# A change to a kernel

A Trainium2 kernel in raw Bass. Each change is traced through the code before it is run; then its result is given, and at the end why.

## The inputs

From the reference program:

~~~python
kernel_name = 'mk_adj_resnorm_d2_adj_r2_647af6'
_drawn_inputs = setup_inputs
def setup_inputs(seed: int=0):
    np.random.seed(seed)
    _w = jnp.asarray
    def _rec_inputs():
        import jax
        import jax.numpy as jnp
        _gk = jax.random.key(seed)
        x = -0.000929 + 1 * jax.random.normal(jax.random.fold_in(_gk, 1), (4096, 128), jnp.float32)
        _a = jax.random.bernoulli(jax.random.fold_in(_gk, 2), 0.00390625, (4096, 4096))
        adj = _a.astype(jnp.int32)
        return (x, adj)
    x, adj = _rec_inputs()
    def _L0_gnn_setup():
        import jax, jax.numpy as jnp
        import numpy as np
        from jax import lax
        N = 4096
        D = 128
        CHUNK = 128
        key = jax.random.key(seed)
        k1, k2 = jax.random.split(key)
        x = jax.random.normal(k1, (N, D), dtype=jnp.float32)
        adj = jax.random.randint(k2, (N, N), 0, 2, dtype=jnp.int32)
        return {'x': x, 'adj': adj}
    _L0_gnn_all = _L0_gnn_setup()
    _L0_gnn_in = {k: v for k, v in _L0_gnn_all.items() if k in ()}
    del _L0_gnn_all
    def _L1_gnn_setup():
        import jax, jax.numpy as jnp
        import numpy as np
        N = 4096
        IN = 128
        OUT = 128
        THR = 0.0001
        ALPHA = 0.2
        NEG = -1000000000.0
        key = jax.random.key(seed)
        k1, k2, k3, k4 = jax.random.split(key, 4)
        inp = jax.random.normal(k1, (N, IN), jnp.float32)
        W = jax.random.normal(k2, (IN, OUT), jnp.float32) * (1.414 * np.sqrt(2.0 / (IN + OUT)))
        a = jax.random.normal(k3, (2 * OUT, 1), jnp.float32) * (1.414 * np.sqrt(2.0 / (2 * OUT + 1)))
        adj = jax.random.randint(k4, (N, N), 0, 2, jnp.int32)
        return {'input': inp, 'W': W, 'a': a, 'adj': adj, 'M': N}
    _L1_gnn_all = _L1_gnn_setup()
    _L1_gnn_in = {k: v for k, v in _L1_gnn_all.items() if k in ('W', 'a')}
    del _L1_gnn_all
    return {'x': x, 'adj': adj, 'L1_gnn_W': _L1_gnn_in['W'], 'L1_gnn_a': _L1_gnn_in['a']}
def setup_inputs(seed=0):
    import zlib
    import numpy as np
    out = dict(_drawn_inputs(seed))
    spreads = {}
    factors = {}
    for name, (base, spread) in spreads.items():
        noise = np.random.default_rng([zlib.crc32(name.encode()), seed]).standard_normal(out[name].shape)
        drawn = base * np.exp(spread * noise) if base else spread * noise
        out[name] = jnp.asarray(drawn.astype(out[name].dtype))
    for name, factor in factors.items():
        out[name] = (out[name] * factor).astype(out[name].dtype)
    return out
~~~

## The kernel

This version passes the check below. Parts that the changes do not touch are left out, as marked.

~~~python
from contextlib import ExitStack
import concourse.bass as bass
import concourse.mybir as mybir
ALU = mybir.AluOpType
ACT = mybir.ActivationFunctionType
AX = mybir.AxisListType
F32, BF16, I32, U32 = mybir.dt.float32, mybir.dt.bfloat16, mybir.dt.int32, mybir.dt.uint32
FP8 = mybir.dt.float8e4
P = 128
N = 4096
D = 128
TILES = N // P
GT = 4
GROUPS = TILES // GT
ROWS = GT * P
SEG = 128
SEGS = N // SEG
PAIRS = SEGS // 2
NONE = SEG - 1
QUARTERS = 4
QUARTER = SEGS // QUARTERS
QPAIRS = QUARTER // 2
# ... lines 23 to 36 stand in the diff
BLOCKS = 10
COUNT, REST, PICKS = BLOCKS, BLOCKS + 1, BLOCKS + 2
CODES = BLOCKS + 3
CODE_UNIT = 512.0
# ... lines 41 to 44 left out
DIRECT = 5
EXTRA = 10
SLOTS = DIRECT + EXTRA
ABSENT = -(2.0 ** 64)
HCOLS = D + 5
ZCOL, TCOL, DCOL, VCOL, SCOL = D, D + 1, D + 2, D + 3, D + 4
HPAD = HCOLS + 1
GATE_COL, LEAST_COL, ROW_COL = ZCOL, TCOL, HCOLS
EPS, THR, ALPHA, NEG = 1e-5, 1e-4, 0.2, -1e9
MARGIN = 1.01
STEEP = 3.0
# ... lines 56 to 59 left out
CHUNKS = N // CHUNK
DENSE_MAX_STEPS = 6
DENSE_ATTEND_STEPS = 20
CHUNK_STEPS = 2
# ... lines 64 to 70 stand in the diff
    for g in range(GROUPS):
        for u in range(PAIRS):
            order.append(("select", g, u))
            for what, at, later in LATE:
# ... lines 75 to 82 left out
    return order + [(what, of, 0) for what, of in TAIL]
FILL = {use: i for i, use in enumerate(fills())}
TAIL_START = len(FILL) - len(TAIL)
# ... lines 86 to 88 left out
    def __call__(self, instruction, passed=None):
# ... lines 90 to 99 left out
    def mark(self, instruction):
        self.n += 1
        instruction.then_inc(self.sem, 1)
        return self.n
    def after(self, n):
        self.eng.wait_ge(self.sem, n)
def build(nc, x, adj, W, a, out, adjT, x1_all, h_all, d_all, v_all):
    with ExitStack() as ctx:
# ... lines 108 to 115 left out
        before = sb("before", [P, P])
# ... lines 117 to 123 left out
        code_row = sb("code_row", [P, SEGS, CODES], BF16)
# ... lines 125 to 143 left out
        acc = sb("acc", [P, 2, ROWS])
# ... lines 145 to 167 left out
        C = sb("C", [P, GT, P])
        CT = sb("CT", [P, ROWS])
        G = sb("G", [P, 32, D])
        extra_max = sb("extra_max", [P, D])
        gmax = sb("gmax", [P, GT, D])
        own = sb("own", [P, GT, D])
        y = sb("y", [P, GT, D])
# ... lines 175 to 178 left out
        x1w = sb("x1w", [P, GT, D])
        x1T = sb("x1T", [P, N])
        h_seg = sb("h_seg", [P, SEGS, HPAD])
# ... lines 182 to 187 left out
        cols = sb("cols", [P, 6])
        r_col = sb("r_col", [P, SEGS])
        minus1 = sb("minus1", [P, 1])
        zero1 = sb("zero1", [P, 1])
        rho2 = sb("rho2", [P, 2, ROWS])
        zt = sb("zt", [P, GT, 2])
# ... lines 194 to 203 left out
        rf_col = sb("rf_col", [P, SEGS])
# ... lines 205 to 212 left out
        at = at_home[:, 0:SEGS * ROWS // 4].bitcast(FP8).rearrange("p (s i) -> p s i", i=ROWS)
        at_flat = at_home[:, 0:SEGS * ROWS // 2]
        at_end = SEGS * ROWS // 4
        codes2 = at_home[:, at_end:at_end + GT * SEGS * CODES].rearrange("p (t s c) -> p t s c", t=GT, s=SEGS)
        codes_of = [codes2, codes]
        h_f = at_home[:, at_end:at_end + SEGS * (D + 2)].rearrange("p (s c) -> p s c", s=SEGS)
        adj_flat = adj_in[:, :, :, :].rearrange("p q t n -> p (q t n)").bitcast(F32)
        at_ring = [at[:, k * PART:(k + 1) * PART, :] for k in range(5)]
# ... lines 221 to 227 stand in the diff
        y4 = G[:, 12:16, :]
        x1in = G[:, 16:24, :].rearrange("p (b t) d -> p b t d", b=2)
        out4 = G[:, 24:32, :].rearrange("p (b t) d -> p b t d", b=2)
        ex_adj = adj_flat[:, N + N // 2:2 * N].bitcast(BF16)
        ex_one = adj_flat[:, 0:N].rearrange("p (s e) -> p s e", e=P)
        ex_rise = x_flat[:, 0:N].rearrange("p (s e) -> p s e", e=P)
        ex_rho = rho2[:, 0, 0:P]
        ex_inv = rho2[:, 0, P:2 * P]
        ex_x1 = gmax[:, 0, :]
        info = gmax[:, :, :].rearrange("p t d -> p (t d)")[:, D:D + HPAD]
# ... lines 238 to 244 left out
        h_flat = h_seg[:, :, :].rearrange("p s c -> p (s c)")[:, 0:N]
        d_chunks = [G_flat, h_flat]
        h_rows = h_flat.rearrange("p (t d) -> p t d", d=D)
# ... lines 248 to 257 left out
        psR = ps("psR", [P, 2, 512])
        psS = ps("psS", [P, 2, 1024])
        psC = ps("psC", [P, 512])
        psA = ps("psA", [P, 512])
        psT = psS[:, :, 512:1024]
        turn_home = psA[:, :].bitcast(BF16).rearrange("p (s i) -> p s i", s=2)
# ... lines 264 to 270 stand in the diff
        weights_loaded = sem("weights_loaded")
        w_aug_ready = sem("w_aug_ready")
        x_blank = sem("x_blank")
        x_loaded = [sem("x_first"), sem("x_loaded")]
# ... lines 275 to 293 left out
        dve_step = sem("dve_step")
# ... lines 295 to 314 left out
        relu_ready = sem("relu_ready")
# ... lines 316 to 319 left out
        u_ready = sem("u_ready")
# ... lines 321 to 415 left out
        def _(sp):
# ... lines 417 to 428 left out
            def load_x(i, s0, s1):
                sp.dma_start(xs[0:96, s0:s1, :], x_s[0:96, s0:s1]).then_inc(x_loaded[i], 16)
                sp.wait_ge(x_blank, i + 1)
                sp.dma_start(xs[96:112, s0:s1, :], x_s[96:112, s0:s1]).then_inc(x_loaded[i], 16)
                sp.dma_start(xs[112:NONE, s0:s1, :], x_s[112:NONE, s0:s1]).then_inc(x_loaded[i], 16)
            load_x(0, 0, QUARTER)
            sp.wait_ge(adj_first, 16)
            load_x(1, QUARTER, SEGS)
            sp.dma_start(w_aug[:, 0:D], W).then_inc(weights_loaded, 16)
            with nc.allow_non_contiguous_dma("two columns of 128"):
                sp.dma_start(a3[:, 0:1], a[D:2 * D, :]).then_inc(weights_loaded, 16)
                sp.dma_start(a3[:, 2:3], a[0:D, :]).then_inc(weights_loaded, 16)
# ... lines 441 to 448 left out
            def load_at(i):
                g, k = ORDER[i]
                s0, s1 = PARTS[k]
# ... lines 452 to 457 left out
                sp.dma_start(at_ring[i % RING][:, 0:s1 - s0, :], adjT[g][:, s0:s1, :]).then_inc(at_loaded[i % RING], 16)
            def load_x1(g):
                if g >= 2:
                    sp.wait_ge(x1_used, g - 1)
                sp.dma_start(x1in[:, g % 2, :, :], x1_g[g]).then_inc(x1_loaded[g % 2], 16)
# ... lines 463 to 465 left out
            for i in range(len(ORDER) + STEPS_AFTER):
                if i < len(ORDER):
                    load_at(i)
                if i == 4:
                    store_x1(GROUPS - 3)
                if i == 10:
# ... lines 472 to 480 stand in the diff
                    load_x1(1)
# ... lines 482 to 489 stand in the diff
                    sp.dma_start(d_x, x_t[t]).then_inc(d_tile_loaded, 16)
                    with sp.Fori(0, CHUNKS // 2) as c:
                        for b in range(2):
                            sp.wait_ge(d_chunk_used, t * CHUNKS + c * 2 + b + 1)
# ... lines 494 to 519 left out
        def _(pool):
# ... lines 521 to 537 left out
            pool.iota(seg16[:, :, :], [[16, SEGS], [0, BLOCKS]], base=0, channel_multiplier=0,
# ... lines 539 to 565 left out
            def gather_extra(g, ks):
                wait_taken(pool, "index", g + 1)
# ... lines 568 to 604 left out
        def _(act):
# ... lines 606 to 611 left out
            def split(k, i):
                s0, s1 = k * QUARTER, (k + 1) * QUARTER
# ... lines 614 to 617 left out
                nc.scalar.copy(x_split[:, i, s0:s1, :], xs[:, s0:s1, :]).then_inc((split_high, split_mid, split_low)[i], 1)
# ... lines 619 to 627 left out
            def heat(g, s):
                n = g * SEGS + s
# ... lines 630 to 632 left out
                nc.scalar.activation(hot[:, n % 4, :], psR[:, n % 2, :], ACT.Relu, bias=is_none[:, :]).then_inc(hot_ready, 1)
            def copy_codes(q):
# ... lines 635 to 638 left out
                nc.scalar.copy(codes_of[g % 2][:, :, k * QUARTER:(k + 1) * QUARTER, :].rearrange("p t s c -> p t (s c)"),
                               psC[:, 0:GT * QUARTER * CODES].rearrange("p (t c) -> p t c", t=GT)).then_inc(codes_copied, 1)
            def copy_turns(g):
                b = wait_fill(act, ("turns", g, 0))
                places, rows = regions(("turns", g, 0))
                if g - 2 < GROUPS:
                    last = nc.scalar.copy(CT[:, :], places)
                if g - 3 >= 0:
                    last = nc.scalar.copy(x1T[:, (g - 3) * ROWS:(g - 2) * ROWS], rows)
                last.then_inc(free[b], 1)
# ... lines 649 to 651 left out
            def save_heads(g):
                b = wait_fill(act, ("heads", g + 3, 0))
                for i, bank in enumerate(regions(("heads", g + 3, 0))):
                    save = nc.scalar.copy(h_seg[:, g * GT + 2 * i:g * GT + 2 * i + 2, 0:HCOLS],
                                          bank[:, 0:2 * HPAD].rearrange("p (t c) -> p t c", c=HPAD)[:, :, 0:HCOLS])
# ... lines 657 to 665 left out
            def scales(n):
                s0, s1 = BATCHES[n]
                wait_taken(act, "heads", GROUPS - 1 + n)
                nc.scalar.activation(r_col[:, s0:s1], h_seg[:, s0:s1, DCOL], ACT.Exp, bias=cols[:, 0:1], scale=1.0 - ALPHA
                                     ).then_inc(cols_ready, 1)
                nc.scalar.activation(h_f[:, s0:s1, ZCOL], h_seg[:, s0:s1, DCOL], ACT.Exp, bias=cols[:, 1:2], scale=ALPHA
                                     ).then_inc(cols_ready, 1)
                nc.scalar.activation(h_f[:, s0:s1, TCOL], h_seg[:, s0:s1, DCOL], ACT.Exp, bias=cols[:, 2:3],
                                     scale=ALPHA - STEEP).then_inc(cols_ready, 1)
            def spread_rho(g):
                if g < BEGUN:
                    b = wait_fill(act, ("spread", g, 0))
# ... lines 678 to 686 stand in the diff
                home = wbuf[i % WEIGHTS_AHEAD]
                if i >= WEIGHTS_AHEAD:
                    act.wait_ge(w_used, i - WEIGHTS_AHEAD + 1)
                elif i == 0:
                    act.wait_ge(turned, GROUPS * PAIRS)
                elif i == 2:
                    wait_fill(act, ("select", GROUPS - 1, PAIRS - 1))
                if k == 0:
                    if g < BEGUN:
                        wait_taken(act, "spread", g)
                    else:
                        act.wait_ge(rho_ready, g - BEGUN + 1)
# ... lines 699 to 705 stand in the diff
                    heat(g, 2 * u)
                    heat(g, 2 * u + 1)
                    if g == 0 and u < 12 and u % 4 < 3:
                        if u == 0:
# ... lines 710 to 723 left out
                    if g == GROUPS - 1 and u == 11:
                        act.wait_ge(shift_ready, 1)
                        scales(0)
                        spread_rho(0)
                    if g == GROUPS - 1 and u == 13:
                        spread_rho(1)
# ... lines 730 to 732 left out
            def logs(g):
                act.wait_ge(zt_ready, g + 1)
                nc.scalar.activation(lnzt[:, :, :], zt[:, :, :], ACT.Ln, bias=zero1[:, :]).then_inc(lnzt_ready, 1)
            def uexp(g):
                act.wait_ge(neg_ready, g + 1)
                nc.scalar.activation(e4, e4, ACT.Exp, bias=zero1[:, :]).then_inc(uexp_ready, 1)
# ... lines 739 to 741 left out
            for i in range(len(ORDER) + STEPS_AFTER):
                if i < len(ORDER):
# ... lines 744 to 746 left out
                if i == 2:
                    save_heads(GROUPS - 3)
                    scales(1)
                if i == 6:
# ... lines 751 to 769 stand in the diff
                        uexp(g)
                    if i == ENDS[g] + 2:
                        deviation1(g)
            act.wait_ge(ex_spread, 1)
            nc.scalar.copy(ex_inv, psS[:, 0, 0:P])
            nc.scalar.activation(ex_rho, psS[:, 0, P:2 * P], ACT.Exp, bias=cols[:, 3:4], scale=1.0 - ALPHA
# ... lines 776 to 778 left out
            for c in range(1, QUARTERS):
                for s in range(c * QUARTER, (c + 1) * QUARTER):
                    nc.scalar.mul(ex_one[:, s, :], ex_inv, h_f[:, s, ZCOL:ZCOL + 1])
                    last = nc.scalar.mul(ex_rise[:, s, :], ex_rho, rf_col[:, s:s + 1])
                last.then_inc(ex_rho_ready, 1)
            act.wait_ge(ex_neg_ready, 1)
            nc.scalar.activation(e4[:, 0, :], e4[:, 0, :], ACT.Exp, bias=zero1[:, :]).then_inc(ex_uexp_ready, 1)
            act.wait_ge(ex_var_ready, 1)
            nc.scalar.sqrt(std[:, 0:1], mv[:, 0, 1:2]).then_inc(ex_std_ready, 1)
            def dense():
                with act.Fori(0, TILES) as t:
# ... lines 790 to 792 left out
                    nc.scalar.copy(d_x1T, psT[:, 0, 0:P]).then_inc(d_x1T_copied, 1)
                    act.wait_ge(d_h_ready, t + 1)
                    nc.scalar.copy(d_hh, psR[:, 0, 0:D])
                    nc.scalar.copy(s_all[:, bass.ds(t, 1)], psR[:, 0, SCOL:SCOL + 1])
                    nc.scalar.copy(d_h[:, 0:1], psR[:, 0, DCOL:DCOL + 1])
                    nc.scalar.activation(sgn, psR[:, 0, VCOL:VCOL + 1], ACT.Sign).then_inc(act_step, 1)
                    act.wait_ge(act_step, t + 1)
                    nc.scalar.square(d_h[:, 1:2], sgn).then_inc(d_h_saved, 1)
                with act.Fori(0, TILES) as t:
                    act.wait_ge(e_logits_ready, t + 1)
                    nc.scalar.activation(d_p, d_z, ACT.Exp, bias=nmx, accum_out=zs).then_inc(e_exp_ready, 1)
                    for c in range(TILES):
                        act.wait_ge(e_turned, TILES * t + c + 1)
                        nc.scalar.copy(d_wT[c % 2], psT[:, 0, 0:P]).then_inc(e_turn_copied, 1)
                    act.wait_ge(e_neg_ready, t + 1)
                    nc.scalar.activation(d_uexp, d_uneg, ACT.Exp).then_inc(e_uexp_ready, 1)
# ... lines 809 to 815 left out
        def _(pe):
            def turn(p):
# ... lines 818 to 827 left out
                for i in range(2):
                    at_col = (2 * u + i - k * QUARTER) * SEG
                    for t in range(GT):
                        mm = nc.tensor.transpose(turn_home[:, i, t * P:(t + 1) * P], adj_in[:, k, t, at_col:at_col + SEG],
                                                 ident_bf[:, :])
                mm.then_inc(turned, 1)
# ... lines 834 to 848 left out
            def select(g, s):
# ... lines 850 to 855 left out
                for k in range(3):
                    mm = nc.tensor.matmul(psS[:, b, s % 2 * ROWS:(s % 2 + 1) * ROWS], x_split[:, k, s, :], hot[:, n % 4, :],
                                          start=(k == 0), stop=(k == 2))
                if s % 2:
                    mm.then_inc(filled[b], 1)
            def code(g, s):
# ... lines 862 to 869 left out
                for t in range(GT):
                    mm = nc.tensor.matmul(code_home[:, t, j, :], hot[:, n % 4, t * P:(t + 1) * P], taken_book[:, :],
                                          start=False, stop=False, skip_group_check=True)
                mm.then_inc(hot_used, 1)
                for t in range(GT):
                    mm = nc.tensor.matmul(code_home[:, t, j, :], at[:, s, t * P:(t + 1) * P], codebook[:, :],
                                          start=False, stop=True, skip_group_check=True)
                if j == QUARTER - 1:
                    mm.then_inc(coded, 1)
# ... lines 879 to 885 left out
            def route(g, bank):
                pe.wait_ge(extra_ready, g + 1)
                wait_taken(pe, "turns", g + 2)
                return nc.tensor.matmul(bank, extra_max[:, :], CT[:, :], start=True, stop=True)
            def extra_idx(g, bank):
                pe.wait_ge(placed, g + 1)
                for t in range(GT):
                    mm = nc.tensor.matmul(bank[:, 0:EXTRA], C[:, t, :], listed[:, g % 2, t, DIRECT:SLOTS],
                                          start=(t == 0), stop=(t == GT - 1))
                return mm
            def acc_turn(g, bank):
                wait_taken(pe, "route", g + 2)
                for t in range(GT):
                    mm = nc.tensor.transpose(bank[:, t * P:(t + 1) * P], accm[:, g % 2, t * P:(t + 1) * P], ident[:, :])
                return mm
            def turned_place(g, bank):
                for t in range(GT):
                    mm = nc.tensor.transpose(bank[:, t * P:(t + 1) * P], C[:, t, :], ident[:, :])
                return mm
            def x1_turn(g, bank):
                pe.wait_ge(x1_ready, g + 1)
                for t in range(GT):
                    mm = nc.tensor.transpose(bank[:, t * P:(t + 1) * P], x1w[:, t, :], ident[:, :])
                return mm
            def late(what, g):
                b = claim((what, g, 0))
                one, two = regions((what, g, 0))
                if what == "turns":
                    if g - 2 < GROUPS:
                        mm = turned_place(g - 2, one)
                    if g - 3 >= 0:
                        mm = x1_turn(g - 3, two)
                if what == "route":
                    if g - 1 < GROUPS:
                        mm = prefix(g - 1, two)
                    if 0 <= g - 2 < GROUPS:
                        mm = route(g - 2, one)
                if what == "index":
                    if g - 1 < GROUPS:
                        mm = extra_idx(g - 1, two)
                    if 0 <= g - 2 < GROUPS:
                        mm = acc_turn(g - 2, one)
                mm.then_inc(filled[b], 1)
            def heads(g):
                b = claim(("heads", g + 3, 0))
                banks = regions(("heads", g + 3, 0))
                wait_taken(pe, "turns", g + 3)
                if g == 0:
                    wait_taken(pe, "weight_sums", 0)
                for t in range(GT):
                    mm = nc.tensor.matmul(banks[t // 2][:, t % 2 * HPAD:t % 2 * HPAD + HCOLS],
                                          x1T[:, (g * GT + t) * P:(g * GT + t + 1) * P], w_aug[:, :], start=True, stop=True)
                mm.then_inc(filled[b], 1)
# ... lines 939 to 949 left out
            def spread_s(g):
                if g < BEGUN:
                    b = claim(("spread", g, 0))
                    if g == 0:
                        pe.wait_ge(w_aug_ready, 1)
                    to_ps, done = regions(("spread", g, 0))[0], filled[b]
                else:
                    if g == BEGUN:
                        wait_taken(pe, "range", 0)
                    else:
                        pe.wait_ge(rho_ready, g - BEGUN)
                    to_ps, done = psS[:, 0, 0:ROWS], s_spread
                nc.tensor.matmul(to_ps, ws_rep[:, :], x1T[:, g * ROWS:(g + 1) * ROWS], start=True, stop=True).then_inc(done, 1)
            def turned_weights():
                b = claim(("turned_weights", 0, 0))
                pe.wait_ge(weights_loaded, 48)
                nc.tensor.transpose(psS[:, b, 0:P], w_aug[:, 0:D], ident[:, :]).then_inc(filled[b], 1)
# ... lines 967 to 975 left out
            for g in range(GROUPS):
                for u in range(PAIRS):
                    n = g * SEGS + 2 * u
# ... lines 979 to 985 left out
                    if u == 2 and g >= 2:
                        late("turns", g)
                    if u == 4 and g >= 3:
                        heads(g - 3)
                    if u == 13 and g >= 1:
                        late("route", g)
                    if u == 14 and g >= 1:
                        late("index", g)
# ... lines 994 to 999 left out
                    if g == GROUPS - 1 and u == 10:
                        spread_s(0)
                    if g == GROUPS - 1 and u == 12:
                        spread_s(1)
            def weigh(i):
                g, k = ORDER[i]
                s0, s1 = PARTS[k]
                home = wbuf[i % WEIGHTS_AHEAD]
                if k == 0:
                    if g == 0:
                        pe.wait_ge(hot_ready, GROUPS * SEGS)
                    elif g == 1:
                        for last in (TAIL_START - 2, TAIL_START - 1):
                            pe.wait_ge(free[last % 2], last // 2 + 1)
# ... lines 1014 to 1030 stand in the diff
                if g:
                    pe.wait_ge(suspects_taken, 2 * g)
                else:
                    wait_taken(pe, "range", 0)
                nc.tensor.matmul(psS[:, 1, 0:GT + 1], two_ones[:, :], suspect[:, 0:GT + 1], start=True, stop=False)
                for t in range(GT - 1):
                    nc.tensor.matmul(psS[:, 1, t + 2:GT + 1], two_ones[:, :],
                                     suspect[:, t + 1:t + 2].to_broadcast([P, GT - 1 - t]),
                                     start=False, stop=False, skip_group_check=True)
                mm = nc.tensor.matmul(psS[:, 1, 0:GT + 1], before_bf[:, :], suspect[:, 1:GT + 2], start=False, stop=True)
                mm.then_inc(suspects_counted, 1)
            def list_suspects(g):
                pe.wait_ge(suspects_placed, g + 1)
                pe.wait_ge(suspects_taken, 2 * g + 1)
                for t in range(GT):
                    mm = nc.tensor.matmul(psS[:, 1, 8:8 + HPAD], C[:, t, :], h_seg[:, g * GT + t, 0:HPAD],
                                          start=(t == 0), stop=(t == GT - 1))
                mm.then_inc(suspects_listed, 1)
            late("turns", GROUPS)
            for i in range(len(ORDER) + STEPS_AFTER):
                if i < len(ORDER):
                    weigh(i)
                if i == 0:
                    heads(GROUPS - 3)
                if i == 2:
                    late("route", GROUPS)
                if i == 3:
# ... lines 1058 to 1078 stand in the diff
                        spread_s(g)
                    if i == ENDS[g] + 2:
                        count_suspects(g)
                    if i == ENDS[g] + 4:
# ... lines 1083 to 1086 left out
            pe.wait_ge(u_ready, GROUPS)
            def ex_turn(c):
                pe.wait_ge(ex_loaded[c], 16)
                for s in range(QUARTER):
                    mm = nc.tensor.transpose(ex_turn_home[c][:, s, :], ex_adj[:, (c * QUARTER + s) * SEG:
                                                                            (c * QUARTER + s + 1) * SEG], ident_bf[:, :])
                mm.then_inc(ex_turned, 1)
            def ex_weigh(c):
                pe.wait_ge(ex_w_ready, c + 1)
                for s in range(c * QUARTER, (c + 1) * QUARTER):
                    mm = nc.tensor.matmul(psR[:, 0, 0:D], ex_rise[:, s, :], h_seg[:, s, 0:D], start=(s == 0),
                                          stop=(s == SEGS - 1))
                if c == QUARTERS - 1:
                    mm.then_inc(ex_summed, 1)
# ... lines 1101 to 1109 left out
            nc.tensor.matmul(psC[:, 0:4], ones[:, :], flag_cols[:, :], start=True, stop=True).then_inc(flag_spread, 1)
            def dense():
                with pe.Fori(0, TILES) as t:
                    pe.wait_ge(d_x1_ready, t + 1)
                    nc.tensor.transpose(psT[:, 0, 0:P], d_x1, ident[:, :]).then_inc(d_x1_turned, 1)
                    pe.wait_ge(d_x1T_copied, t + 1)
                    nc.tensor.matmul(psR[:, 0, 0:HCOLS], d_x1T, w_aug[:, :], start=True, stop=True
# ... lines 1117 to 1119 left out
                with pe.Fori(0, TILES) as t:
                    pe.wait_ge(e_weights_ready, t + 1)
                    for c in range(TILES):
                        pe.wait_ge(e_turn_copied, TILES * t + c + 1)
                        nc.tensor.transpose(psT[:, 0, 0:P], d_p[:, c * P:(c + 1) * P], ident[:, :]
                                            ).then_inc(e_turned, 1)
                        pe.wait_ge(e_turn_copied, TILES * t + c + 2)
                        mm = nc.tensor.matmul(psR[:, 0, 0:D], d_wT[c % 2], h_rows[:, c, :],
                                              start=(c == 0), stop=(c == TILES - 1))
                    mm.then_inc(e_sum_ready, 1)
# ... lines 1130 to 1134 left out
        def _(dve):
# ... lines 1136 to 1189 left out
            def split_off(k, i):
                s0, s1 = k * QUARTER, (k + 1) * QUARTER
# ... lines 1192 to 1194 left out
            V.memset(xs[96:P, QUARTER:SEGS, :], ABSENT).then_inc(x_blank, 1)
# ... lines 1196 to 1297 left out
            def place_extras(g):
                b = wait_fill(dve, ("route", g + 1, 0))
# ... lines 1300 to 1302 left out
                wait_taken(dve, "route", g + 1)
# ... lines 1304 to 1310 left out
            def list_extras(g):
                b = wait_fill(dve, ("index", g + 1, 0))
# ... lines 1313 to 1317 left out
            def direct_max(g, half):
# ... lines 1319 to 1326 left out
                if g:
                    wait_taken(dve, "index", g + 1)
# ... lines 1329 to 1342 left out
            def take_route(g):
                b = wait_fill(dve, ("route", g + 2, 0))
                take = V.tensor_tensor(accm[:, g % 2, :], accm[:, g % 2, :], regions(("route", g + 2, 0))[0], ALU.max)
                if g + 1 >= GROUPS:
                    take.then_inc(free[b], 1)
            def aggregate(g):
                b = wait_fill(dve, ("index", g + 2, 0))
# ... lines 1350 to 1354 left out
            def add_own(g):
                wait_taken(dve, "index", g + 2)
# ... lines 1357 to 1367 left out
            def normalise(g):
# ... lines 1369 to 1375 left out
                for t in range(GT):
                    last = V.tensor_scalar(x1w[:, t, :], y[:, t, :], mv[:, t, 0:1], rstd[:, t:t + 1], ALU.subtract, ALU.mult)
                last.then_inc(x1_ready, 1)
# ... lines 1379 to 1382 left out
            def take_shift():
# ... lines 1384 to 1389 left out
                V.tensor_scalar(cols[:, 3:4], shift[:, :], 1.0 - ALPHA, None, ALU.mult).then_inc(shift_ready, 1)
            def ranges():
                wait_taken(dve, "heads", GROUPS + 2)
# ... lines 1393 to 1408 left out
            def row_columns():
                V.tensor_scalar(h_seg[:, :, ROW_COL], row_id[:, :], -1.0, float(N), ALU.mult, ALU.add)
                V.tensor_tensor(rf_col[:, :], r_col[:, :], h_f[:, :, ZCOL], ALU.mult).then_inc(ex_cols_ready, 1)
            def scale_part(k):
                s0, s1 = PARTS[k]
                dve.wait_ge(cols_ready, 3 * max(1, k - 1))
                V.tensor_tensor(h_f[:, s0:s1, 0:D], h_seg[:, s0:s1, 0:D],
                                h_f[:, s0:s1, ZCOL:ZCOL + 1].to_broadcast([P, s1 - s0, D]), ALU.mult).then_inc(h_scaled, 1)
            for g in range(GROUPS):
                for u in range(PAIRS):
# ... lines 1419 to 1450 left out
                    if g == GROUPS - 1:
                        if u == 5:
                            V.tensor_copy(ws_rep[:, :], w_aug[:, SCOL:SCOL + 1].to_broadcast([P, P])).then_inc(w_aug_ready, 1)
                        if u == 6:
                            wait_taken(dve, "heads", GROUPS - 1)
# ... lines 1456 to 1458 left out
                        if u in (12, 13):
                            scale_part(u - 12)
                join(g)
            def mask_part(i):
                g, k = ORDER[i]
                m = PARTS[k][1] - PARTS[k][0]
                home = wbuf[i % WEIGHTS_AHEAD]
                dve.wait_ge(at_loaded[i % RING], 16 * (i // RING + 1))
# ... lines 1467 to 1480 stand in the diff
                after(b)
                V.tensor_scalar(zt[:, :, 0], zt[:, :, 0], THR * MARGIN, None, ALU.mult).then_inc(zt_ready, 1)
                after(a)
# ... lines 1484 to 1490 stand in the diff
                V.tensor_scalar(e4, u4, 0.0, None, ALU.min).then_inc(neg_ready, 1)
                V.tensor_scalar(p4, u4, 0.0, None, ALU.max).then_inc(dve_step, 1)
                own_t.n += 1
                return own_t.n
            pos_mark = {}
            def find_suspects(g):
# ... lines 1497 to 1499 left out
                a = mark(V.scalar_tensor_tensor(out=delta2[:, :], in0=lnzt[:, :, 0], scalar=1.0 / ALPHA, in1=delta[:, :],
# ... lines 1501 to 1522 left out
            def finish(g):
# ... lines 1524 to 1528 left out
                for t in range(GT):
                    last = V.tensor_scalar(out4[:, g % 2, t, :], y4[:, t, :], mv[:, t, 0:1], rstd[:, t:t + 1],
                                           ALU.subtract, ALU.mult)
                last.then_inc(out_ready, 1)
# ... lines 1533 to 1547 left out
            def take_list(g):
                dve.wait_ge(suspects_listed, g + 1)
                if g:
                    V.tensor_tensor(info, info, psS[:, 1, 8:8 + HPAD], ALU.add).then_inc(suspects_taken, 1)
                else:
                    V.tensor_copy(info, psS[:, 1, 8:8 + HPAD]).then_inc(suspects_taken, 1)
            for i in range(len(ORDER) + STEPS_AFTER):
                if i < len(ORDER):
                    mask_part(i)
                if i == 0:
# ... lines 1558 to 1560 left out
                    scale_part(2)
# ... lines 1562 to 1567 left out
                if i == 2:
                    decode(GROUPS - 1, 1)
                    make_lists(GROUPS - 1, 0)
                    scale_part(3)
# ... lines 1572 to 1580 left out
                    list_extras(GROUPS - 1)
                    add_own(GROUPS - 2)
                if i == 5:
                    sums(GROUPS - 2)
# ... lines 1585 to 1610 stand in the diff
                        finish(g)
                        place_suspects(g)
                    if i == ENDS[g] + 5:
                        take_list(g)
                for g in range(GROUPS):
                    if i == ENDS[g] + 1:
# ... lines 1617 to 1620 left out
                    if i == ENDS[g]:
# ... lines 1622 to 1650 left out
            def quarter(home, c):
                return home[:, c * QUARTER:(c + 1) * QUARTER, :]
            def ex_products():
                ex.mark(V.tensor_tensor(quarter(ex_rise, 0), of_rows(ex_rho), of_sources(rf_col[:, :], 0), ALU.mult))
                ex.mark(V.tensor_tensor(quarter(ex_one, 0), of_rows(ex_inv), of_sources(h_f[:, :, ZCOL], 0), ALU.mult))
# ... lines 1656 to 1670 left out
            done = [ex.n]
# ... lines 1672 to 1688 left out
            V.tensor_scalar(e4[:, 0, :], u4[:, 0, :], 0.0, None, ALU.min).then_inc(ex_neg_ready, 1)
# ... lines 1690 to 1734 left out
            V.tensor_scalar(flag[:, :], psC[:, 0:4], 0.0, None, ALU.not_equal).then_inc(flag_checked, 1)
# ... lines 1736 to 1739 left out
            def dense_max(t):
# ... lines 1741 to 1746 left out
                with dve.Fori(0, CHUNKS // 2) as c:
                    for b in range(2):
# ... lines 1749 to 1752 left out
                        V.tensor_tensor(summed_, d_chunks[b].rearrange("p (j d) -> p j d", d=D),
                                        d_bias[:, bass.ds((c * 2 + b) * CHUNK, CHUNK)].unsqueeze(2)
                                        .to_broadcast([P, CHUNK, D]), ALU.add).then_inc(d_chunk_used, 1)
# ... lines 1756 to 1826 left out
    for name, cols in ("x1_dram", D), ("h_dram", D), ("d_dram", 1), ("v_dram", 1):
        args.append(nc.dram_tensor(name, (N, cols), _mybir.dt.float32, kind="Internal").ap())
# ... lines 1829 to 1831 left out
~~~

## The check

Each version is built for the chip and then run in the instruction-level simulator with its race detector on. The run must end, and the outputs must be finite and agree with the reference within bounds. A version can fail by a data race, a semaphore race, a deadlock, NaN or inf, wrong values, a read of memory that it has not written, or a refusal by the build. The simulator fills memory that was never written with NaN and refuses most reads of bytes that still belong to an earlier tile.

## Change 1, to the kernel above

~~~diff
--- before.py
+++ after.py
@@ -23,14 +23,17 @@
 PARTS = [(0, 6), (6, 12), (12, 18), (18, 24), (24, 28), (28, 32)]
 PART = 6
 NPARTS = len(PARTS)
-BEGUN = 3
+BEGUN = 4
 ORDER = ([(g, k) for g in range(BEGUN) for k in range(4)] + [(g, k) for k in (4, 5) for g in range(BEGUN)]
          + [(g, k) for g in range(BEGUN, GROUPS) for k in range(NPARTS)])
 AT = {part: i for i, part in enumerate(ORDER)}
 SEGS_DONE = [sum(PARTS[k][1] - PARTS[k][0] for g, k in ORDER[:i + 1]) for i in range(len(ORDER))]
-ENDS = [17, 20, 24, 27, 31, 37, 43, 49]
+ENDS = [23, 25, 27, 29, 32, 37, 43, 49]
 STEPS_AFTER = 7
 RING, WEIGHTS_AHEAD = 5, 4
+SPLIT_GROUP = BEGUN - 1
+HOME = {g: g if g < SPLIT_GROUP else (g - BEGUN) % 3 for g in range(GROUPS) if g != SPLIT_GROUP}
+TAKEN_FIRST = {4: 1, 5: 4, 6: 4, 7: 5}
 BATCHES = [(0, 20), (20, 24), (24, 28), (28, 32)]
 SHIFT_SEGS = BATCHES[0][1]
 BLOCK = 15
@@ -64,7 +67,7 @@
 LATE = [("turns", 2, (2, 3)), ("heads", 4, (3,)), ("route", 13, (1, 2)), ("index", 14, (1, 2))]
 WEIGHTS = [("turned_weights", 5), ("weight_sums", 7)]
 EARLY = [("shift", 7, 0), ("spread", 10, 0), ("spread", 12, 1)]
-TAIL = [("turns", 8), ("heads", 8), ("route", 8), ("index", 8), ("spread", 2), ("turns", 9), ("heads", 9), ("route", 9),
+TAIL = [("turns", 8), ("heads", 8), ("route", 8), ("index", 8), ("spread", 2), ("spread", 3), ("turns", 9), ("heads", 9), ("route", 9),
         ("index", 9), ("turns", 10), ("heads", 10), ("range", 0)]
 def fills():
     order = []
@@ -221,7 +224,7 @@
         w_homes = [adj_flat[:, 0:PART * ROWS], adj_flat[:, PART * ROWS:2 * PART * ROWS], x_flat[:, 0:PART * ROWS],
                    x_flat[:, PART * ROWS:2 * PART * ROWS]]
         wbuf = [home.rearrange("p (s i) -> p s i", i=ROWS) for home in w_homes]
-        rho = [rho2[:, 0, :], rho2[:, 1, :], acc[:, 0, :]]
+        rho = [rho2[:, 0, :], rho2[:, 1, :], acc[:, 0, :], acc[:, 1, :]]
         u4 = G[:, 0:4, :]
         e4 = G[:, 4:8, :]
         p4 = G[:, 8:12, :]
@@ -264,7 +267,11 @@
         code_home = psC[:, 0:GT * QUARTER * CODES].rearrange("p (t s c) -> p t s c", t=GT, s=QUARTER)
         ex_turn_home = [bank.bitcast(BF16).rearrange("p (s e) -> p s e", e=P)
                         for bank in (psA[:, :], psC[:, :], psR[:, 1, :], psT[:, 1, :])]
-        sums_home = [[psR[:, 0, :], psR[:, 1, :]], [psT[:, 0, :], psT[:, 1, :]], [psA[:, :], psC[:, :]]]
+        sums_banks = [[psR[:, 0, :], psR[:, 1, :]], [psT[:, 0, :], psT[:, 1, :]], [psA[:, :], psC[:, :]]]
+        def sums_of(g, t):
+            if g == SPLIT_GROUP:
+                return sums_banks[1 + t // 2][t % 2][:, 2 * HPAD:3 * HPAD]
+            return sums_banks[HOME[g]][t // 2][:, t % 2 * HPAD:(t % 2 + 1) * HPAD]
         consts_pool = sem("consts_pool")
         consts_dve = sem("consts_dve")
         adj_first = sem("adj_first")
@@ -472,9 +479,9 @@
                     load_own(GROUPS - 1)
                 if i == 11:
                     store_x1(GROUPS - 2)
-                if i == 16:
+                if i == 22:
                     store_x1(GROUPS - 1)
-                if i == 17:
+                if i == 23:
                     sp.wait_ge(x1_stored, 16 * GROUPS)
                     sp.wait_ge(extra_ready, GROUPS)
                     load_x1(0)
@@ -482,8 +489,8 @@
                 for g in range(GROUPS):
                     if i == min(ENDS[g] + 7, len(ORDER) + STEPS_AFTER - 1):
                         store_out(g)
-                        if g + 2 < GROUPS:
-                            load_x1(g + 2)
+                    if i == ENDS[g] + 6 and g + 2 < GROUPS:
+                        load_x1(g + 2)
             def dense():
                 with sp.Fori(0, TILES) as t:
                     sp.dma_start(d_adj, adj_t[t]).then_inc(d_tile_loaded, 16)
@@ -678,9 +685,9 @@
                     from_ps, done = regions(("spread", g, 0))[0], free[b]
                 else:
                     act.wait_ge(s_spread, g - BEGUN + 1)
-                    act.wait_ge(relu_ready, SEGS_DONE[AT[g - 3, NPARTS - 1]])
+                    act.wait_ge(relu_ready, SEGS_DONE[AT[g - 4, NPARTS - 1]])
                     from_ps, done = psS[:, 0, 0:ROWS], rho_ready
-                nc.scalar.activation(rho[g % 3], from_ps, ACT.Exp, bias=cols[:, 3:4], scale=1.0 - ALPHA).then_inc(done, 1)
+                nc.scalar.activation(rho[g % 4], from_ps, ACT.Exp, bias=cols[:, 3:4], scale=1.0 - ALPHA).then_inc(done, 1)
             def relu_part(i):
                 g, k = ORDER[i]
                 s0, s1 = PARTS[k]
@@ -699,7 +706,7 @@
                 if g == 0:
                     act.wait_ge(cols_ready, 3 * max(1, k - 1))
                 for s in range(s0, s1):
-                    nc.scalar.activation(home[:, s - s0, :], rho[g % 3], ACT.Relu, bias=minus1[:, :],
+                    nc.scalar.activation(home[:, s - s0, :], rho[g % 4], ACT.Relu, bias=minus1[:, :],
                                          scale=r_col[:, s:s + 1]).then_inc(relu_ready, 1)
             for g in range(GROUPS):
                 for u in range(PAIRS):
@@ -751,19 +758,22 @@
                     deviation(GROUPS - 2)
                 if i == 7:
                     spread_rho(2)
+                if i == 8:
+                    spread_rho(3)
+                if i == 9:
                     copy_turns(GROUPS + 1)
-                if i == 8:
+                if i == 10:
                     save_heads(GROUPS - 2)
                     scales(2)
-                if i == 11:
+                if i == 17:
                     deviation(GROUPS - 1)
-                if i == 12:
+                if i == 18:
                     copy_turns(GROUPS + 2)
-                if i == 13:
+                if i == 19:
                     save_heads(GROUPS - 1)
                     scales(3)
                 for g in range(GROUPS):
-                    if g >= BEGUN and i == AT[g, 0] - 3:
+                    if g >= BEGUN and i == AT[g, 0] - 2:
                         spread_rho(g)
                     if i == ENDS[g] + 1:
                         logs(g)
@@ -1014,17 +1024,16 @@
                     elif g == 2:
                         pe.wait_ge(codes_copied, GROUPS * QUARTERS)
                         pe.wait_ge(at_ready, GROUPS * PAIRS)
-                    else:
-                        pe.wait_ge(u_ready, g - 2)
+                    elif g >= BEGUN:
+                        pe.wait_ge(u_ready, TAKEN_FIRST[g])
                 if g == 0:
                     pe.wait_ge(h_scaled, k + 1)
                 pe.wait_ge(w_ready, i + 1)
                 for s in range(s0, s1):
                     for t in range(GT):
-                        at_col = t % 2 * HPAD
-                        mm = nc.tensor.matmul(sums_home[g % 3][t // 2][:, at_col:at_col + D + 2],
-                                              home[:, s - s0, t * P:(t + 1) * P], h_f[:, s, :],
-                                              start=(s == 0 and t % 2 == 0), stop=(s == SEGS - 1), skip_group_check=True)
+                        mm = nc.tensor.matmul(sums_of(g, t)[:, 0:D + 2], home[:, s - s0, t * P:(t + 1) * P], h_f[:, s, :],
+                                              start=(s == 0 and t % 2 == 0 and g != SPLIT_GROUP), stop=(s == SEGS - 1),
+                                              skip_group_check=True)
                 mm.then_inc(w_used, 1)
             def count_suspects(g):
                 pe.wait_ge(suspects_known, g + 1)
@@ -1058,21 +1067,23 @@
                     late("index", GROUPS)
                 if i == 4:
                     spread_s(2)
+                if i == 5:
+                    spread_s(3)
                 if i == 6:
                     late("turns", GROUPS + 1)
                 if i == 7:
                     heads(GROUPS - 2)
-                if i == 8:
+                if i == 11:
                     late("route", GROUPS + 1)
-                if i == 9:
+                if i == 13:
                     late("index", GROUPS + 1)
-                if i == 11:
+                if i == 15:
                     late("turns", GROUPS + 2)
-                if i == 12:
+                if i == 16:
                     heads(GROUPS - 1)
-                if i == 13:
+                if i == 18:
                     find_range()
-                if i == 14:
+                if i == 19:
                     spread_s(BEGUN)
                 for g in range(GROUPS):
                     if g > BEGUN and i == AT[g - 1, 0]:
@@ -1467,14 +1478,17 @@
                 dve.wait_ge(relu_ready, SEGS_DONE[i])
                 V.scalar_tensor_tensor(out=home[:, 0:m, :], in0=home[:, 0:m, :], scalar=1.0,
                                        in1=at_ring[i % RING][:, 0:m, :], op0=ALU.add, op1=ALU.mult).then_inc(w_ready, 1)
-            def num(g, b):
-                return sums_home[g % 3][b][:, 0:2 * HPAD].rearrange("p (t c) -> p t c", c=HPAD)
             def take_sums(g):
                 tiles = slice(g * GT, (g + 1) * GT)
                 dve.wait_ge(w_used, AT[g, NPARTS - 1] + 1)
                 V.tensor_scalar(lnrho[:, :], h_seg[:, tiles, SCOL], 1.0 - ALPHA, cols[:, 3:4], ALU.mult, ALU.add)
-                for b in range(2):
-                    a = mark(V.tensor_copy(zt[:, 2 * b:2 * b + 2, :], num(g, b)[:, :, D:D + 2]))
+                if g == SPLIT_GROUP:
+                    for t in range(GT):
+                        a = mark(V.tensor_copy(zt[:, t, :], sums_of(g, t)[:, D:D + 2]))
+                else:
+                    for b in range(2):
+                        two = sums_banks[HOME[g]][b][:, 0:2 * HPAD].rearrange("p (t c) -> p t c", c=HPAD)
+                        a = mark(V.tensor_copy(zt[:, 2 * b:2 * b + 2, :], two[:, :, D:D + 2]))
                 after(a)
                 a = mark(V.reciprocal(rz[:, :], zt[:, :, 0]))
                 b = mark(V.tensor_scalar(h_seg[:, tiles, LEAST_COL], zt[:, :, 0], THR, None, ALU.mult))
@@ -1484,7 +1498,7 @@
                 a = mark(V.tensor_tensor(h_seg[:, tiles, GATE_COL], rz[:, :], deg[:, tiles], ALU.mult))
                 after(a)
                 for t in range(GT):
-                    last = V.scalar_tensor_tensor(out=u4[:, t, :], in0=num(g, t // 2)[:, t % 2, 0:D], scalar=h_seg[:, g * GT + t, GATE_COL:GATE_COL + 1],
+                    last = V.scalar_tensor_tensor(out=u4[:, t, :], in0=sums_of(g, t)[:, 0:D], scalar=h_seg[:, g * GT + t, GATE_COL:GATE_COL + 1],
                                                   in1=h_seg[:, g * GT + t, 0:D], op0=ALU.mult, op1=ALU.add)
                 last.then_inc(u_ready, 1)
                 dve.wait_ge(u_ready, g + 1)
@@ -1585,26 +1599,26 @@
                 if i == 6:
                     normalise(GROUPS - 2)
                     make_lists(GROUPS - 1, 2)
-                if i == 7:
+                if i == 10:
                     direct_max(GROUPS - 1, 0)
                     direct_max(GROUPS - 1, 1)
-                if i == 8:
+                if i == 11:
+                    scale_part(4)
+                if i == 13:
                     extra_rows(GROUPS - 1)
-                    scale_part(4)
-                if i == 9:
+                if i == 15:
                     take_route(GROUPS - 1)
-                if i == 10:
+                if i == 16:
                     aggregate(GROUPS - 1)
                     add_own(GROUPS - 1)
                     sums(GROUPS - 1)
-                if i == 11:
+                if i == 17:
                     normalise(GROUPS - 1)
-                if i == 13:
+                if i == 19:
+                    scale_part(5)
                     ranges()
-                    scale_part(5)
-                if i == 14:
+                if i == 21:
                     take_ranges()
-                if i == 15:
                     row_columns()
                 for g in range(GROUPS - 1):
                     if i == ENDS[g] + 3:
~~~

### Trace

1. Hunks in diff order.
 - Constants: `BEGUN` 3→4, new `ENDS`, `SPLIT_GROUP`=3, `HOME`, `TAKEN_FIRST`.
 - `TAIL`: adds `("spread", 3)`.
 - `rho`: gains `acc[:, 1, :]`.
 - `sums_home` becomes `sums_banks`/`sums_of`. Group 3 takes columns 268:402 of both psT banks, psA and psC.
 - SP: `store_x1(7)` moves to 22, the `load_x1(0)` block to 23, `load_x1(g+2)` to ENDS+6.
 - ACT: rho index becomes `g % 4`, the relu_ready wait uses g-4, steps are renumbered, `spread_rho(3)` is added.
 - PE `weigh`: u_ready threshold comes from `TAKEN_FIRST`, and `start` is off for group 3. PE late steps are renumbered, `spread_s(3)` added.
 - DVE: `take_sums` reads through the new homes, and late steps are renumbered.

2. ORDER by hand. k 0..3 of groups 0..3 fill 0..15, k=4 gives 16..19, k=5 gives 20..23, then groups 4..7 fill 24..47. So AT[g,5] = 20, 21, 22, 23, 29, 35, 41, 47. ENDS = 23, 25, 27, 29, 32, 37, 43, 49 are all at or after these. The loops run i=0..54, and ENDS[7]+5 = 54 is reached.

3. Do the homes fit and keep their sums? HPAD = 134, so the third slot is 268..401, inside 512 fp32. Group 3 tile t maps to psT[0], psT[1], psA, psC for t=0..3. All its matmuls have start=False, so the bits must be clear. Group 1 (i=4) has start at t=0 and t=2, which are psT[0] and psT[1]. Group 2 (i=8) has it on psA and psC. The Trainium skill's PSUM page says a first matmul clears the whole 2 KiB bank over the quadrants written, M is 128 here, and no printed matmul into those banks between i=4 or 8 and i=12 touches columns 268..401. The first write overwrites, later ones add. The sums are sound.

4. Is a home reused too early? Group 4 (home 0) waits u_ready 1, group 0 taken. Group 5 (home 1) clears the psT banks, which also hold group 3, and waits 4. Group 6 waits 4, covering groups 2 and 3. Group 7 (home 0) waits 5, group 4 taken. `take_sums` increments u_ready once per group, so each threshold matches.

5. rho. Slots 0..3 serve groups 0..3. `spread_rho(4)` runs at ACT i=22 and waits for relus through AT[0,5]=20, already issued. Relu at 24 waits rho_ready 1. Group 3's rho is written at ACT i=8 and first used at 12. Could acc[:, 1] still serve selection for group 7? PE reaches `spread_s(3)` only after `weigh(5)`, which needs w_ready 6 from `mask_part(5)`, issued after `join(7)`. Any read of acc after the join lies in omitted lines, so this is not decided further.

6. The inserted tail fill shifts later parity. FILL derives indices from the list, and TAIL_START stays before the tail, so `free[last % 2]` is unchanged. PE order is index 8 (i=3), spread 2 (4), spread 3 (5), turns 9 (6), which matches the list. `claim` and `regions` are left out. Whether turns 9 waits for spread 3 in every bank it uses cannot be read.

7. Deadlock around the range. PE at i=19 stops in `spread_s(4)` on `wait_taken(pe, "range", 0)`, and DVE releases it in `take_ranges` at i=21. Before stopping, PE has done `weigh(19)`, so w_used = 20. Relu 21 needs 18, so it runs. Mask 21 needs its load, whose ring predecessor is mask 16. ACT at 19 does `save_heads(7)` and `scales(3)`, and heads(7) was issued at PE 16. `scale_part(5)` on DVE 19 needs cols_ready 12, available from ACT 19. `scale_part(4)` on DVE 11 needs 9, from ACT 10, and is used at PE 16. No printed cycle appears.

8. Spacing of two between ENDS. At i=28 DVE iterates g=0 first, so `take_list(0)` raises suspects_taken to 2, which releases PE's `count_suspects(1)` (wait 2, issued at i=27). Then `place_suspects(1)` makes it 3, which `list_suspects(1)` at 29 expects. PE blocked at 27 has w_used 28, and relu 28 needs 25. This closes. `take_sums(1)` at 25 now precedes `finish(0)` at 26. The printed part of `finish` reads y4, mv and rstd, none written in the printed part of `take_sums`; its first lines are hidden.

9. SP moves. `load_x1(2)` at i=29 waits x1_used 1. `load_at(29)` just before it reuses the slot of part 24, which DVE has masked before 28. `load_x1(3)` is at 31 and `load_x1(4)` at 33, each with buffer parity g % 2 and the matching x1_used wait. This is legal and not circular.

10. Two groups now share banks while one is being read. `take_sums(1)` waits `dve.wait_ge(w_used, AT[g, NPARTS - 1] + 1)` = 22, that is weighs 0..21. It then copies from psT[0] and psT[1], and later reads them again for u4. But `weigh(23)`, group 3 with k=5, still has s=28..31 to write into psT[0] (t=0) and psT[1] (t=1). Is weigh 23 ordered before this read by another path?
 - DVE is at i=25. If mask_part(25) came first, it waits relu 25, whose ACT wait is `w_used` ≥ 25-4+1 = 22. That is the same 22.
 - Masks 24 and 23 need 21 and 20.
 - at_loaded for 25 depends on masking of part 20, not on PE.
 - `take_sums(0)` waits 21.
 - Group 0's printed logarithm and exponent waits go through ACT i=24, where relu 24 needs 21.
 - Besides w_ready at each weigh, PE's next waits on DVE are u_ready 1 at `weigh(24)` and suspects_known at i=25. These hold PE after weigh 23 and do not make DVE wait for it.
 So on the printed lines neither access precedes the other.

11. Does that matter with disjoint columns (0..267 against 268..401)? The PSUM page says the chip raises PSUM_COLLISION for any two engines on the same bank × quadrant, disjoint columns included, and that semaphores must guard by bank. Both accesses span all four quadrants. The three homes of the old layout never shared a bank, so w_used of the group's last part was enough there. Now it is not.

12. Is group 2 exposed too? `take_sums(2)` itself waits only w_used 23. At i=27, however, relu 27 needs w_used 24, so mask_part(27), if issued first in the step as the loop prints, covers weigh 23. Group 3 waits 24 itself, and group 4 then writes psR. Only `take_sums(1)` is open.

13. Weighing. Accumulation, reuse thresholds, rho slots and the range handshake hold up. The gap is DVE reading the psT banks for group 1 after w_used 22 while PE's weigh 23 may write them. It is a possible rather than certain overlap in time, since PE's last short part often finishes early, and the byte ranges are disjoint. A checker that looks only at bytes or at actual timing would let it by. The forecast is an unordered PSUM bank conflict, with the unseen `claim` and `regions` lines as a second risk.

Verdict before the run: it fails with a data race (chance of passing: 42 in 100).

### Result

The version failed with a data race.

~~~text
PsumBankConflict: PSUM bank conflict (core 0): DVE READ(psS) and the earlier PE WRITE(psS) both use PSUM bank 3, partitions 0-31, and nothing orders them: the earlier instruction is PE instruction #4846 and engine DVE is only synchronized with PE instructions through #4817.
Prior Instruction I-9270 :  PE Matmult out=[dt.float32@psS_set+780:[[2048, 128], [1, 130]]] in=[dt.float32@at_home_set+8126:[[8256, 128], [1, 130]], dt.float32@x_split_set+4608:[[6144, 128], [1, 128]]] start_tensor_calc=False stop_tensor_calc=True tile_size=(128, 128) tile_position=(0, 0) 
Current Instruction I-11930 : DVE TensorCopy out=[dt.float32@zt_set:[[8, 128], [1, 4]]] in=[dt.float32@psS_set+640:[[2048, 128], [134, 2], [1, 2]]]  update:S[dve_step]++1
~~~

## Trying a fix

Step 10's fault: `psS_set+640` is group 1's `zt` read in psT[0]; the write at +780 (column 268, segment 31) belongs to weigh 23; #4817 ends weigh 21. `take_sums` must wait for `SPLIT_GROUP`'s last part, explicitly for group 2's shared banks too.

~~~diff
--- before.py
+++ after.py
@@ -1481,5 +1481,5 @@
             def take_sums(g):
                 tiles = slice(g * GT, (g + 1) * GT)
-                dve.wait_ge(w_used, AT[g, NPARTS - 1] + 1)
+                dve.wait_ge(w_used, AT[max(g, SPLIT_GROUP) if g else g, NPARTS - 1] + 1)
                 V.tensor_scalar(lnrho[:, :], h_seg[:, tiles, SCOL], 1.0 - ALPHA, cols[:, 3:4], ALU.mult, ALU.add)
                 if g == SPLIT_GROUP:
~~~

Groups 1 and 2 now wait for `w_used` 24, which follows every group 3 write to their banks. `mask_part(23)` precedes both waits on DVE, and weigh 23 needs no later DVE work, so no cycle appears. The old run had already passed the tail fills. What remains is the closer spacing from step 25 on, where `take_sums(1)` precedes `finish(0)`, and values never compared before; hidden scratch reuse is the main risk. Chance of passing: 77 in 100.

The patched version passed the check.

The run confirms that waiting for `w_used` 24 orders group 1's reads after weigh 23, though it was not run on a chip. This cures the fault. Group 2's explicit wait only repeats an order that mask 27 already gave (step 12). The patch gives up overlapping `take_sums(1)` with weighs 22 and 23.

## Why change 1 failed

The deciding rule, in the message and the Trainium skill's PSUM page, is order by bank and quadrant, not by columns. Before the change each of the three homes had its own banks.

On a chip an overlap would raise `PSUM_COLLISION` and spoil reads. Whether the two meet is not run: DVE issues masks 24 and 25 between releasing weigh 23 and this copy, so an overlap looks unlikely, though nothing in the failing version forbids it.

The trace in hindsight. Steps 10 and 11 decided it, and both hold. Step 3's "The sums are sound" leaned on the left-out `regions`, since late fills run between parts 4 and 12; the patched version's pass settles that in the simulator, as it does step 6's parity doubt and step 5's `acc` doubt. Step 8's "makes it 3" also used left-out lines of `place_suspects`. Step 12 is right: relu 27 needs `w_used` 24, so only group 1 was open. Step 13's early finish of PE is a guess, not run.

To carry over. When accumulation groups are packed into spare columns of a PSUM bank, check that each read of the bank is ordered, before or after, against every write that another engine makes to the same bank and quadrant, whichever group the write belongs to.
